# A change to a kernel

A Trainium2 kernel in raw Bass. Each change is traced through the code before it is run; then its result is given, and at the end why.

## The inputs

The reference program's inputs, by name, type and shape:

~~~text
dense_ctx: float32 [1024, 16]
ids: int32 [1024, 32]
tbl_0: float32 [12500, 16]
tbl_1: float32 [12500, 16]
tbl_2: float32 [12500, 16]
tbl_3: float32 [12500, 16]
tbl_4: float32 [125000, 16]
tbl_5: float32 [1000, 16]
tbl_6: float32 [1000, 16]
tbl_7: float32 [12500, 16]
tbl_8: float32 [125000, 16]
tbl_9: float32 [125000, 16]
tbl_10: float32 [1250, 16]
tbl_11: float32 [1000, 16]
tbl_12: float32 [1250, 16]
tbl_13: float32 [125000, 16]
tbl_14: float32 [1000, 16]
tbl_15: float32 [1000, 16]
tbl_16: float32 [1250, 16]
tbl_17: float32 [1000, 16]
tbl_18: float32 [1000, 16]
tbl_19: float32 [125000, 16]
tbl_20: float32 [1250, 16]
tbl_21: float32 [1250, 16]
tbl_22: float32 [1250, 16]
tbl_23: float32 [1250, 16]
tbl_24: float32 [1000, 16]
tbl_25: float32 [125000, 16]
tbl_26: float32 [1250, 16]
tbl_27: float32 [125000, 16]
tbl_28: float32 [1250, 16]
tbl_29: float32 [1250, 16]
tbl_30: float32 [12500, 16]
tbl_31: float32 [1000, 16]
W_top1: float32 [272, 512]
b_top1: float32 [512]
W_top2: float32 [512, 256]
b_top2: float32 [256]
W_top3: float32 [256, 1]
L0_rec_W0: float32 [128, 1024]
L0_rec_b0: float32 [128]
L0_rec_W1: float32 [128, 2048]
L0_rec_b1: float32 [128]
L0_rec_W2: float32 [128, 2048]
L0_rec_b2: float32 [128]
~~~

## The kernel

This version passes the check below.

~~~python
import concourse.bass as bass
from concourse import mybir
from contextlib import ExitStack
FIELDS = 32
EMBED = 16
BATCH = 1024
MAPS = 128
HALF = MAPS // 2
GROUPS = 4
SAMPLES = 32
CHUNKS = BATCH // SAMPLES
COLS = SAMPLES * EMBED
PER_GROUP = SAMPLES // GROUPS
TILES = FIELDS * HALF // 128
BLOCK = 4
BLOCKS = TILES // BLOCK
PAIR = 2
PAIRS = TILES // PAIR
STEP = 8
SHIFTS = [[0, 8, 12, 16], [8, 16, 20, 24], [4, 20, 24, 28], [12, 28, 32, 36]]
assert all(SHIFTS[q + 1][b] == SHIFTS[q][b] + STEP for q in (0, 2) for b in range(BLOCKS))
MID = BLOCK
MIDN = FIELDS // 2
MID_HH, MID_LH, MID_HL = (slice(q * FIELDS, q * FIELDS + MIDN) for q in (1, 2, 3))
COPIES = 3
ROWS = COPIES * FIELDS
DENSE = 16
HID1, HID2 = 512, 256
BLOCKS1, BLOCKS2 = HID1 // 128, HID2 // 128
PARTS = 3
DENSE_LH, DENSE_HL = slice(0, DENSE), slice((PARTS - 1) * DENSE, PARTS * DENSE)
EARLY = 3
LOADED = 16 * 2
TOP_LOADS = 7
KIND = ["P", "W", "D", "P", "W", "D", "P", "W"]
ORDER = {k: [g for g in range(PAIRS) if KIND[g] == k] for k in "WPD"}
MAKE = {1: [0, 1, 2, 3, 4, ("low", 2), 5, 6, 7, ("low", 5)],
        2: [0, 1, 2, 3, 4, ("low", 2), 5, 6, 7, ("low", 5)]}
USE = {1: [1, 0, 4, 2, 3, 7, 5, 6],
       2: [1, 0, 4, 2, 3, 7, 5, 6]}
SPLIT = [g for g in range(PAIRS) if KIND[g] != "W"]
L0_PAIRS = 2
NW, NP, ND = (len(ORDER[k]) for k in "WPD")
WRING, PRING, DRING = 4, 3, 2
W_CHUNK = 2 * NW + L0_PAIRS
assert W_CHUNK % WRING == 0 and 2 * NP % PRING == 0 and 2 * ND % DRING == 0
def shift(k, quarter):
    return SHIFTS[quarter][k // BLOCK] + k % BLOCK
def in_block(g):
    return g * PAIR // BLOCK
def last_made(layer, block=None):
    return [g for g in MAKE[layer] if not isinstance(g, tuple) and block in (None, in_block(g))][-1]
def first_of_block(layer, g):
    return [h for h in MAKE[layer] if not isinstance(h, tuple) and in_block(h) == in_block(g)][0] == g
def is_last(c):
    return isinstance(c, int) and c == CHUNKS - 1
def whole0(c, g):
    return g if isinstance(c, int) and c == 0 else L0_PAIRS + W_CHUNK * (c - 1) + NW + g
def number(layer, c, g):
    kind, j = KIND[g], ORDER[KIND[g]].index(g)
    if kind == "W":
        before = 0 if layer == 1 else NW + (0 if is_last(c) else L0_PAIRS)
        return L0_PAIRS + W_CHUNK * c + before + j
    n = NP if kind == "P" else ND
    return 2 * n * c + (layer - 1) * n + j
def slot0(c, g):
    return (g if isinstance(c, int) and c == 0 else L0_PAIRS + NW + g) % WRING
def slot(layer, c, g):
    kind = KIND[g]
    at_zero = number(layer, CHUNKS - 1 if is_last(c) else 0, g)
    return at_zero % {"W": WRING, "P": PRING, "D": DRING}[kind]
def wait(eng, semaphore, count):
    if not (isinstance(count, int) and count < 1):
        eng.wait_ge(semaphore, count)
def dlrm_tower(nc, tables, ids, field_base, dense_t, w0a, w0b, w0ma, w0mb,
               w1_whole, w1_split, w2_whole, w2_split,
               bias0, bias1, bias2, wt1, bt1, wt2, bt2, wt3, out):
    fp32 = mybir.dt.float32
    fp32r = mybir.dt.float32r
    i32 = mybir.dt.int32
    ALU = mybir.AluOpType
    ACT = mybir.ActivationFunctionType
    AX = mybir.AxisListType
    ctx = ExitStack()
    with ctx:
        def sb(name, shape, dt=fp32):
            return ctx.enter_context(nc.sbuf_tensor(name, shape, dt))
        def sem(name):
            return ctx.enter_context(nc.semaphore(name))
        scratch = nc.dram_tensor("x_scratch", [CHUNKS, ROWS, COLS], fp32, kind="Internal")
        ids_sb = sb("ids_sb", [128, CHUNKS * PER_GROUP], i32)
        base_sb = sb("base_sb", [128, 1])
        rows_sb = sb("rows_sb", [128, CHUNKS * PER_GROUP], i32)
        rows_now = [sb(f"rows_now{s}", [128, PER_GROUP], i32) for s in range(2)]
        gathered = [sb(f"gathered{s}", [128, PER_GROUP * EMBED]) for s in range(2)]
        xsh, xsh_at = [], []
        for s in range(2):
            xsh.append(sb(f"xsh{s}", [128, TILES, COLS]))
            xsh_at.append(nc.sbuf_base - TILES * COLS * 4)
        xall = [sb(f"xall{s}", [128, COLS]) for s in range(2)]
        whole = [sb(f"whole{s}", [128, PAIR, COLS]) for s in range(WRING)]
        pfull = sb("pfull", [128, PRING, PAIR, COLS])
        phigh = [sb(f"phigh{s}", [128, PAIR, COLS], fp32r) for s in range(PRING)]
        plow = [sb(f"plow{s}", [128, PAIR, COLS], fp32r) for s in range(PRING)]
        dhigh = [sb(f"dhigh{s}", [128, PAIR, COLS], fp32r) for s in range(DRING)]
        dlow = [sb(f"dlow{s}", [128, PAIR, COLS], fp32r) for s in range(DRING)]
        midfull = sb("midfull", [128, COLS])
        midhigh = sb("midhigh", [128, COLS], fp32r)
        zmid = sb("zmid", [128, COLS], fp32r)
        kept01 = [sb(f"kept01{s}", [128, COLS]) for s in range(2)]
        kept2 = [sb(f"kept2{s}", [128, COLS]) for s in range(2)]
        pool01 = sb("pool01", [128, BATCH])
        pool2 = sb("pool2", [128, BATCH])
        w0ma_sb = sb("w0ma_sb", [128, MAPS])
        w0mb_sb = sb("w0mb_sb", [128, MAPS])
        w0 = sb("w0", [128, BLOCK, MAPS])
        w0m = sb("w0m", [128, MAPS])
        wmid = sb("wmid", [128, MAPS], fp32r)
        ww = {n: sb(f"w{n}_whole", [128, PAIR * NW, MAPS]) for n in (1, 2)}
        wh = {n: sb(f"w{n}_high", [128, PAIR * len(SPLIT), MAPS], fp32r) for n in (1, 2)}
        wl = {n: sb(f"w{n}_low", [128, PAIR * len(SPLIT), MAPS], fp32r) for n in (1, 2)}
        bias = [sb(f"bias{n}_sb", [128, 1]) for n in range(3)]
        wt1_sb = sb("wt1_sb", [128, 2, HID1])
        wt1d_sb = sb("wt1d_sb", [PARTS * DENSE, HID1])
        dense_sb = sb("dense_sb", [PARTS * DENSE, BATCH])
        bt1_sb = sb("bt1_sb", [128, HID1 // 128])
        wt2_sb = sb("wt2_sb", [128, HID1 // 128, HID2])
        bt2_sb = sb("bt2_sb", [128, HID2 // 128])
        wt3_sb = sb("wt3_sb", [128, HID2 // 128])
        parts = [nc.alloc_sbuf_tensor_at(f"parts{s}", [128, n, COLS], fp32r, offset=xsh_at[s])
                 for s, n in enumerate((15, 4))]
        def spare(s, first, tiles):
            return parts[s][:, first:first + tiles, :]
        wt1_high, wt1_low = spare(0, 0, 2), spare(0, 2, 2)
        wt2_high, wt2_low = (spare(0, t, 2).rearrange("p t (v j) -> p (t v) j", v=2)
                             for t in (4, 6))
        dense_parts = spare(0, 8, 2).rearrange("p t n -> p (t n)")[0:PARTS * DENSE, :]
        wt1d_parts = spare(0, 10, 1)[0:PARTS * DENSE, 0, :]
        pool_high, pool_low = ([spare(0, t, 2), spare(1, t - 11, 2)] for t in (11, 13))
        hid2 = xsh[1][:, 12:12 + 2 * BLOCKS2, :].rearrange("p (m h) n -> p m (h n)", h=2)
        hid1_full = pfull[:, :, :, :].rearrange("p s t n -> p (s t) n")
        FULL_RING = PAIR * PRING
        hid1_high = [[dhigh[m // PAIR][:, m % PAIR, :] for m in range(BLOCKS1)],
                     [phigh[m // PAIR][:, m % PAIR, :] for m in range(BLOCKS1)]]
        hid1_low = [[dlow[m // PAIR][:, m % PAIR, :] for m in range(BLOCKS1)],
                    [plow[m // PAIR][:, m % PAIR, :] for m in range(BLOCKS1)]]
        flat = pfull[:, :, :, :].rearrange("p s t n -> p (s t n)")
        n_split = PAIR * len(SPLIT) * MAPS
        wraw = {n: flat[:, (n - 1) * n_split:n * n_split].rearrange("p (t m) -> p t m", m=MAPS)
                for n in (1, 2)}
        w0a_sb = whole[2][:, 0, :].rearrange("p (t m) -> p t m", m=MAPS)
        w0b_sb = whole[2][:, 1, :].rearrange("p (t m) -> p t m", m=MAPS)
        y_sb = whole[3][0:1, :, :].rearrange("p t n -> p (t n)")
        banks = ctx.enter_context(nc.psum_tensor("banks", [128, 8, COLS], fp32))
        y0, y1, y2 = (banks[:, n, :] for n in range(3))
        h1, h2 = (banks[:, n, :] for n in range(3, 5))
        xps = banks[:, 5, :]
        dfull = banks[:, 6:8, :]
        HID1_BANKS = [[0, 3, 5, 1], [6, 7, 4, 2]]
        HID2_BANKS = [[0, 3], [5, 1]]
        Y_BANKS = [6, 7]
        ids_loaded = sem("ids_loaded")
        rows_ready = sem("rows_ready")
        rows_staged = sem("rows_staged")
        gather_done = [sem(f"gather_done{s}") for s in range(2)]
        scratch_written = [sem(f"scratch_written{s}") for s in range(2)]
        xall_loaded = [sem(f"xall_loaded{s}") for s in range(2)]
        xsh_loaded = [[sem(f"xsh_loaded{s}_{b}") for b in range(BLOCKS)] for s in range(2)]
        w0_loaded = sem("w0_loaded")
        w12_loaded = sem("w12_loaded")
        bias_loaded = sem("bias_loaded")
        top_loaded = sem("top_loaded")
        w0_ready = sem("w0_ready")
        weights_staged = sem("weights_staged")
        high_weights = sem("high_weights")
        low_weights = sem("low_weights")
        xps_ready = sem("xps_ready")
        made = {k: sem(f"made_{k}") for k in "WPD"}
        high = {k: sem(f"high_{k}") for k in "PD"}
        low = {k: sem(f"low_{k}") for k in "PD"}
        used = {k: sem(f"used_{k}") for k in "WPD"}
        zeroed = sem("zeroed")
        mid_full = sem("mid_full")
        mid_rounded = sem("mid_rounded")
        mid_high = sem("mid_high")
        mid_low = sem("mid_low")
        y0_ready = sem("y0_ready")
        h1_ready = sem("h1_ready")
        h2_ready = sem("h2_ready")
        kept0_ready = sem("kept0_ready")
        kept1_ready = sem("kept1_ready")
        kept2_ready = sem("kept2_ready")
        pooled01 = sem("pooled01")
        pooled2 = sem("pooled2")
        top_high = sem("top_high")
        top_low = sem("top_low")
        hid1_psum = sem("hid1_psum")
        hid1_rounded = sem("hid1_rounded")
        hid1_ready = sem("hid1_ready")
        hid2_psum = sem("hid2_psum")
        hid2_ready = sem("hid2_ready")
        y_psum = sem("y_psum")
        y_ready = sem("y_ready")
        y_stored = sem("y_stored")
        def shifted_rows(first):
            return bass.AP(tensor=scratch, offset=first * COLS,
                           ap=[[ROWS * COLS, CHUNKS], [STEP * COLS, 2],
                               [COLS, FIELDS], [1, BLOCK * COLS]])
        every_quarter = bass.AP(tensor=scratch, offset=0,
                                ap=[[ROWS * COLS, CHUNKS], [0, GROUPS], [COLS, FIELDS], [1, COLS]])
        block = ctx.enter_context(nc.Block())
        def all_copies(j):
            return bass.AP(tensor=scratch, offset=j * PER_GROUP * EMBED,
                           ap=[[ROWS * COLS, CHUNKS], [COLS, FIELDS], [FIELDS * COLS, COPIES],
                               [1, PER_GROUP * EMBED]])
        TOP_SPLITS = {
            "dense": [(dense_sb[:, :], dense_parts, dense_parts, DENSE_HL)],
            "wt1d": [(wt1d_sb[:, :], wt1d_parts, wt1d_parts, DENSE_LH)],
            "wt1": [(wt1_sb[:, :, :], wt1_high, wt1_low, slice(0, 128))],
            "pool of half 0": [(pool01[:, 0:COLS], pool_high[0][:, 0, :], pool_low[0][:, 0, :], slice(0, 128)),
                               (pool2[:, 0:COLS], pool_high[0][:, 1, :], pool_low[0][:, 1, :], slice(0, 128))],
            "wt2": [(wt2_sb[:, :, :], wt2_high, wt2_low, slice(0, 128))],
            "pool of half 1": [(pool01[:, COLS:], pool_high[1][:, 0, :], pool_low[1][:, 0, :], slice(0, 128)),
                               (pool2[:, COLS:], pool_high[1][:, 1, :], pool_low[1][:, 1, :], slice(0, 128))],
        }
        def splits_done(name):
            return list(TOP_SPLITS).index(name) + 1
        def out_ready(eng, layer, c):
            g = USE[layer][-1]
            eng.wait_ge(used[KIND[g]], number(layer, c, g) + 1)
        @block.sync
        def _(sp):
            sp.dma_start(ids_sb[:, :], ids).then_inc(ids_loaded, 16)
            sp.dma_start(base_sb[:, :], field_base).then_inc(ids_loaded, 16)
            def feed(c, s, i, first=False):
                sp.wait_ge(gather_done[s], 16 * PER_GROUP * (i + 1))
                for j in range(GROUPS):
                    sp.dma_start(
                        all_copies(j)[c],
                        gathered[s][j * FIELDS:(j + 1) * FIELDS, :].unsqueeze(1)
                        .to_broadcast([FIELDS, COPIES, PER_GROUP * EMBED]),
                    ).then_inc(scratch_written[s], 16)
                sp.wait_ge(scratch_written[s], 16 * GROUPS * (i + 1))
                for b in range(BLOCKS):
                    if not first:
                        g = last_made(2, b)
                        sp.wait_ge(made[KIND[g]], number(2, c - 2, g) + 1)
                    if b == 0:
                        sp.dma_start(xall[s][:, :], every_quarter[c]).then_inc(xall_loaded[s], 16)
                    for q in range(0, GROUPS, 2):
                        sp.dma_start(
                            xsh[s][q * FIELDS:(q + 2) * FIELDS, b * BLOCK:(b + 1) * BLOCK, :],
                            shifted_rows(SHIFTS[q][b])[c],
                        ).then_inc(xsh_loaded[s][b], 16)
            for s in range(2):
                feed(s, s, 0, first=True)
            with sp.Fori(1, CHUNKS // 2) as i:
                for s in range(2):
                    feed(2 * i + s, s, i)
            sp.wait_ge(y_ready, 2)
            sp.dma_start(out.rearrange("b one -> one b"), y_sb).then_inc(y_stored, 16)
            sp.wait_ge(y_stored, 16)
        @block.gpsimd
        def _(pool):
            def stage_rows(c, s):
                nc.gpsimd.tensor_copy(rows_now[s][:, :], rows_sb[:, bass.ds(c * PER_GROUP, PER_GROUP)]
                                      ).then_inc(rows_staged, 1)
                pool.wait_ge(rows_staged, 1)
                pool.sem_inc(rows_staged, -1)
            def gather(s, n):
                pool.indirect_dma_start(
                    out=gathered[s][:, n * EMBED:(n + 1) * EMBED], out_offset=None,
                    in_=tables,
                    in_offset=bass.IndirectOffsetOnAxis(ap=rows_now[s][:, n:n + 1], axis=0),
                ).then_inc(gather_done[s], 16)
            def take_low(layer, c, g):
                n, k = number(layer, c, g), slot(layer, c, g)
                pool.wait_ge(high["P"], n + 1)
                wait(pool, used["P"], n - PRING + 1)
                nc.gpsimd.tensor_tensor(plow[k][:, :, :], pfull[:, k, :, :], phigh[k][:, :, :],
                                        ALU.subtract).then_inc(low["P"], 1)
            def take_mid_low(c):
                pool.wait_ge(mid_high, c + 1)
                wait(pool, y0_ready, c)
                nc.gpsimd.tensor_tensor(zmid[:, :], midfull[:, :], midhigh[:, :],
                                        ALU.subtract).then_inc(mid_low, 1)
            half = PER_GROUP // 2
            share = {1: [2, 1, 1], 2: [2, 1, 1]}
            def free_buffer(s, i):
                pool.wait_ge(scratch_written[s], 16 * GROUPS * (i + 1))
            def chunk(c, s, i):
                for layer, ahead, first in ((1, 2, half), (2, 3, 0)):
                    gathers = not (isinstance(c, int) and c + ahead >= CHUNKS)
                    to = s if ahead == 2 else 1 - s
                    if gathers and first == 0:
                        free_buffer(to, i + s)
                        stage_rows(c + ahead, to)
                    n = first
                    for j, g in enumerate(ORDER["P"]):
                        take_low(layer, c, g)
                        if layer == 1 and j == NP - 1 and not is_last(c):
                            take_mid_low(c + 1)
                        for _ in range(share[layer][j] if gathers else 0):
                            gather(to, n)
                            n += 1
            pool.wait_ge(rows_ready, 1)
            for s in range(2):
                stage_rows(s, s)
                for n in range(PER_GROUP):
                    gather(s, n)
            free_buffer(0, 0)
            stage_rows(2, 0)
            for n in range(half):
                gather(0, n)
            take_mid_low(0)
            for s in range(2):
                chunk(s, s, 0)
            with pool.Fori(1, CHUNKS // 2 - 2) as i:
                for s in range(2):
                    chunk(2 * i + s, s, i)
            for c in range(CHUNKS - 4, CHUNKS):
                chunk(c, c % 2, c // 2)
        @block.scalar
        def _(act):
            act.dma_start(w0a_sb, w0a).then_inc(w0_loaded, 16)
            act.dma_start(w0b_sb, w0b).then_inc(w0_loaded, 16)
            act.dma_start(w0ma_sb[MID_HH, :], w0ma).then_inc(w0_loaded, 16)
            act.dma_start(w0mb_sb[MID_HH, :], w0mb).then_inc(w0_loaded, 16)
            for n, b in enumerate((bias0, bias1, bias2)):
                act.dma_start(bias[n][:, :], b).then_inc(bias_loaded, 16)
            for n, w in ((1, w1_split), (2, w2_split)):
                act.dma_start(wraw[n], w).then_inc(weights_staged, 16)
            for n, w in ((1, w1_whole), (2, w2_whole)):
                act.dma_start(ww[n][:, :, :], w).then_inc(w12_loaded, 16)
            act.wait_ge(w0_ready, GROUPS + 2)
            act.wait_ge(zeroed, 3)
            nc.scalar.copy(wmid[MID_HH, :], w0m[MID_HH, :])
            nc.scalar.copy(wmid[MID_HL, :], w0m[MID_HH, :]).then_inc(high_weights, 1)
            act.wait_ge(weights_staged, 2 * 16)
            for n in (1, 2):
                nc.scalar.copy(wh[n][:, :, :], wraw[n]).then_inc(high_weights, 1)
            top = [(wt1_sb[:, :, :], wt1[0:2 * 128, :].rearrange("(t p) n -> p t n", p=128)),
                   (wt1d_sb[:, :], wt1[2 * 128:2 * 128 + DENSE, :].unsqueeze(0)
                    .to_broadcast([PARTS, DENSE, HID1])),
                   (dense_sb[:, :], dense_t.unsqueeze(0).to_broadcast([PARTS, DENSE, BATCH])), (bt1_sb[:, :], bt1),
                   (wt2_sb[:, :, :], wt2.rearrange("(t p) n -> p t n", p=128)),
                   (bt2_sb[:, :], bt2), (wt3_sb[:, :], wt3)]
            act.wait_ge(bias_loaded, 3 * 16)
            def relu(dst, src, b):
                return nc.scalar.activation(dst, src, ACT.Relu, bias=b)
            def copy_x(c, s, i):
                act.wait_ge(xall_loaded[s], 16 * (i + 1))
                if not (isinstance(c, int) and c == 0):
                    act.wait_ge(made["W"], whole0(c - 1, L0_PAIRS - 1) + 1)
                nc.scalar.copy(xps, xall[s][:, :]).then_inc(xps_ready, 1)
            def take_high(layer, c, g):
                kind, n, k = KIND[g], number(layer, c, g), slot(layer, c, g)
                full = pfull[:, k, :, :] if kind == "P" else dfull
                act.wait_ge(made[kind], n + 1)
                wait(act, used[kind], n - (PRING if kind == "P" else DRING) + 1)
                nc.scalar.copy((phigh if kind == "P" else dhigh)[k][:, :, :], full
                               ).then_inc(high[kind], 1)
            def take_mid_high(c):
                act.wait_ge(mid_full, c + 1)
                nc.scalar.copy(midhigh[MID_HL, :], midfull[MID_HL, :]).then_inc(mid_rounded, 1)
                act.wait_ge(mid_rounded, c + 1)
                nc.scalar.copy(midfull[MID_LH, :], midhigh[MID_HL, :])
                nc.scalar.copy(midfull[MID_HH, :], midhigh[MID_HL, :]).then_inc(mid_high, 1)
            def after_layer0(c, s):
                act.wait_ge(y0_ready, c + 1)
                if not (isinstance(c, int) and c == 0):
                    g = last_made(1)
                    act.wait_ge(made[KIND[g]], number(1, c - 1, g) + 1)
                relu(h1[0:HALF, :], y0[HALF:MAPS, :], bias[0][HALF:MAPS, :])
                relu(h1[HALF:MAPS, :], y0[HALF:MAPS, :], bias[0][HALF:MAPS, :]).then_inc(h1_ready, 1)
                wait(act, pooled01, c - 1)
                relu(kept01[s][0:HALF, :], y0[0:HALF, :], bias[0][0:HALF, :]).then_inc(kept0_ready, 1)
            def after_layer2(c, s):
                out_ready(act, 2, c)
                wait(act, pooled2, c - 1)
                relu(kept2[s][:, :], y2, bias[2][:, :]).then_inc(kept2_ready, 1)
            def round_top(name):
                for x, high_part, _, _ in TOP_SPLITS[name]:
                    rounding = nc.scalar.copy(high_part, x)
                rounding.then_inc(top_high, 1)
            def hidden1(n, m):
                b = n * BLOCKS1 + m
                act.wait_ge(hid1_psum, b + 1)
                wait(act, hid1_ready, b - FULL_RING + 1)
                bank = banks[:, HID1_BANKS[n][m], :]
                relu(hid1_full[:, b % FULL_RING, :], bank, bt1_sb[:, m:m + 1])
                relu(hid1_high[n][m], bank, bt1_sb[:, m:m + 1]).then_inc(hid1_rounded, 1)
            def chunk(c, s, i, first=False, last=False):
                if last:
                    act.wait_ge(top_loaded, TOP_LOADS * 16)
                    g = last_made(2)
                    act.wait_ge(made[KIND[g]], number(2, c - 1, g) + 1)
                    round_top("dense")
                take_high(1, c, SPLIT[0])
                if last:
                    round_top("wt1d")
                    round_top("wt1")
                if not last:
                    copy_x(c + 1, 1 - s, i + s)
                for g in SPLIT[1:3]:
                    take_high(1, c, g)
                if not first:
                    after_layer2(c - 1, 1 - s)
                if last:
                    act.wait_ge(pooled01, CHUNKS // 2)
                    act.wait_ge(pooled2, CHUNKS // 2)
                    round_top("pool of half 0")
                take_high(1, c, SPLIT[3])
                take_high(1, c, SPLIT[4])
                if not last:
                    take_mid_high(c + 1)
                out_ready(act, 1, c)
                relu(h2[0:HALF, :], y1[0:HALF, :], bias[1][0:HALF, :])
                relu(h2[HALF:MAPS, :], y1[0:HALF, :], bias[1][0:HALF, :]).then_inc(h2_ready, 1)
                take_high(2, c, SPLIT[0])
                relu(kept01[s][HALF:MAPS, :], y1[HALF:MAPS, :], bias[1][HALF:MAPS, :]
                     ).then_inc(kept1_ready, 1)
                for g in SPLIT[1:3]:
                    take_high(2, c, g)
                if not last:
                    after_layer0(c + 1, 1 - s)
                for g in SPLIT[3:]:
                    take_high(2, c, g)
            copy_x(0, 0, 0)
            take_mid_high(0)
            after_layer0(0, 0)
            for s in range(2):
                chunk(s, s, 0, first=s == 0)
            for dst, src in top:
                act.dma_start(dst, src).then_inc(top_loaded, 16)
            with act.Fori(1, CHUNKS // 2 - 1) as i:
                for s in range(2):
                    chunk(2 * i + s, s, i)
            for s in range(2):
                chunk(CHUNKS - 2 + s, s, CHUNKS // 2 - 1, last=s == 1)
            after_layer2(CHUNKS - 1, 1)
            round_top("wt2")
            for n in range(2):
                for m in range(BLOCKS1):
                    hidden1(n, m)
                    if n == 0 and m == 0:
                        act.wait_ge(pooled01, CHUNKS)
                        act.wait_ge(pooled2, CHUNKS)
                        round_top("pool of half 1")
            for n in range(2):
                for m in range(BLOCKS2):
                    act.wait_ge(hid2_psum, n * BLOCKS2 + m + 1)
                    relu(hid2[:, m, n * COLS:(n + 1) * COLS], banks[:, HID2_BANKS[n][m], :],
                         bt2_sb[:, m:m + 1]).then_inc(hid2_ready, 1)
            for n in range(2):
                act.wait_ge(y_psum, n + 1)
                nc.scalar.copy(y_sb[:, n * COLS:(n + 1) * COLS], banks[0:1, Y_BANKS[n], :]).then_inc(y_ready, 1)
        @block.vector
        def _(dve):
            dve.wait_ge(ids_loaded, 2 * 16)
            nc.vector.tensor_scalar(rows_sb[:, :], ids_sb[:, :], base_sb[:, 0:1], None,
                                    ALU.add).then_inc(rows_ready, 1)
            dve.wait_ge(w0_loaded, 4 * 16)
            nc.vector.tensor_copy(w0[0:FIELDS, 0, :], w0a_sb[0:FIELDS, 0, :]).then_inc(w0_ready, 1)
            for q in range(1, GROUPS):
                part = slice(q * FIELDS, (q + 1) * FIELDS)
                nc.vector.tensor_tensor(w0[part, 0, :], w0a_sb[part, 0, :], w0b_sb[part, 0, :],
                                        ALU.add).then_inc(w0_ready, 1)
            nc.vector.tensor_tensor(w0[:, 1:BLOCK, :], w0a_sb[:, 1:BLOCK, :], w0b_sb[:, 1:BLOCK, :],
                                    ALU.add).then_inc(w0_ready, 1)
            nc.vector.tensor_tensor(w0m[MID_HH, :], w0ma_sb[MID_HH, :], w0mb_sb[MID_HH, :],
                                    ALU.add).then_inc(w0_ready, 1)
            nc.vector.memset(midfull[:, :], 0.0).then_inc(zeroed, 1)
            nc.vector.memset(midhigh[:, :].bitcast(fp32), 0.0).then_inc(zeroed, 1)
            nc.vector.memset(wmid[:, :].bitcast(fp32), 0.0).then_inc(zeroed, 1)
            dve.wait_ge(high_weights, 1)
            nc.vector.tensor_tensor(wmid[MID_LH, :], w0m[MID_HH, :], wmid[MID_HH, :],
                                    ALU.subtract).then_inc(low_weights, 1)
            for n in (1, 2):
                dve.wait_ge(high_weights, 1 + n)
                nc.vector.tensor_tensor(wl[n][:, :, :], wraw[n], wh[n][:, :, :],
                                        ALU.subtract).then_inc(low_weights, 1)
            def twice(t):
                return t.unsqueeze(1).to_broadcast([128, PAIR, COLS])
            def make(layer, c, s, g):
                kind, n, k = KIND[g], number(layer, c, g), slot(layer, c, g)
                if kind == "W":
                    wait(dve, used["W"], n - WRING + 1)
                    dst = whole[k][:, :, :]
                elif kind == "P":
                    wait(dve, low["P"], n - PRING + 1)
                    dst = pfull[:, k, :, :]
                else:
                    wait(dve, low["D"], n)
                    dst = dfull
                nc.vector.tensor_tensor(dst, xsh[s][:, g * PAIR:(g + 1) * PAIR, :],
                                        twice(h1 if layer == 1 else h2), ALU.mult
                                        ).then_inc(made[kind], 1)
            def take_low(layer, c, g):
                n, k = number(layer, c, g), slot(layer, c, g)
                dve.wait_ge(high["D"], n + 1)
                wait(dve, used["D"], n - DRING + 1)
                nc.vector.tensor_tensor(dlow[k][:, :, :], dfull, dhigh[k][:, :, :],
                                        ALU.subtract).then_inc(low["D"], 1)
            def layer0_mid(c, s, i):
                dve.wait_ge(xsh_loaded[s][MID // BLOCK], LOADED * (i + 1))
                wait(dve, mid_low, c)
                if isinstance(c, int) and c == 0:
                    dve.wait_ge(zeroed, 3)
                nc.vector.tensor_tensor(midfull[MID_HL, :], xsh[s][MID_HH, MID, :], xps[MID_HH, :],
                                        ALU.mult).then_inc(mid_full, 1)
            def layer0(c, s, i):
                at_start = isinstance(c, int) and c == 0
                dve.wait_ge(xps_ready, c + 1)
                if not at_start:
                    layer0_mid(c, s, i)
                dve.wait_ge(xsh_loaded[s][0], LOADED * (i + 1))
                for g in range(L0_PAIRS):
                    n = whole0(c, g)
                    wait(dve, used["W"], n - WRING + 1)
                    nc.vector.tensor_tensor(whole[slot0(c, g)][:, :, :],
                                            xsh[s][:, g * PAIR:(g + 1) * PAIR, :], twice(xps),
                                            ALU.mult).then_inc(made["W"], 1)
                if at_start:
                    layer0_mid(c, s, i)
            def pool_kept2(c, s):
                dve.wait_ge(kept2_ready, c + 1)
                nc.vector.tensor_reduce(pool2[:, bass.ds(c * SAMPLES, SAMPLES)],
                                        kept2[s][:, :].rearrange("p (b e) -> p b e", e=EMBED),
                                        axis=AX.X, op=ALU.add).then_inc(pooled2, 1)
            def pool_kept01(c, s):
                dve.wait_ge(kept0_ready, c + 1)
                dve.wait_ge(kept1_ready, c + 1)
                nc.vector.tensor_reduce(pool01[:, bass.ds(c * SAMPLES, SAMPLES)],
                                        kept01[s][:, :].rearrange("p (b e) -> p b e", e=EMBED),
                                        axis=AX.X, op=ALU.add).then_inc(pooled01, 1)
            def take_top_low(name):
                dve.wait_ge(top_high, splits_done(name))
                for x, high_part, low_part, rows in TOP_SPLITS[name]:
                    taking = nc.vector.tensor_tensor(low_part[rows], x[rows], high_part[rows],
                                                     ALU.subtract)
                taking.then_inc(top_low, 1)
            def hidden1_low(n, m):
                b = n * BLOCKS1 + m
                dve.wait_ge(hid1_rounded, b + 1)
                nc.vector.tensor_tensor(hid1_low[n][m], hid1_full[:, b % FULL_RING, :],
                                        hid1_high[n][m], ALU.subtract).then_inc(hid1_ready, 1)
            def chunk(c, s, i, first=False, last=False):
                for layer, h_ready in ((1, h1_ready), (2, h2_ready)):
                    dve.wait_ge(h_ready, c + 1)
                    for step in MAKE[layer]:
                        if isinstance(step, tuple):
                            take_low(layer, c, step[1])
                            continue
                        if layer == 1 and first_of_block(1, step):
                            dve.wait_ge(xsh_loaded[s][in_block(step)], LOADED * (i + 1))
                        make(layer, c, s, step)
                    if layer == 1 and not last:
                        layer0(c + 1, 1 - s, i + s)
                    if layer == 1 and not first:
                        pool_kept2(c - 1, 1 - s)
                        pool_kept01(c - 1, 1 - s)
                    if layer == 1 and last:
                        for name in ("dense", "wt1d", "wt1", "pool of half 0"):
                            take_top_low(name)
            layer0(0, 0, 0)
            for s in range(2):
                chunk(s, s, 0, first=s == 0)
            with dve.Fori(1, CHUNKS // 2 - 1) as i:
                for s in range(2):
                    chunk(2 * i + s, s, i)
            for s in range(2):
                chunk(CHUNKS - 2 + s, s, CHUNKS // 2 - 1, last=s == 1)
            pool_kept01(CHUNKS - 1, 1)
            pool_kept2(CHUNKS - 1, 1)
            take_top_low("wt2")
            for n in range(2):
                for m in range(BLOCKS1):
                    hidden1_low(n, m)
                    if n == 0 and m == 0:
                        take_top_low("pool of half 1")
        @block.tensor
        def _(pe):
            def contract(layer, c, y):
                for g in USE[layer]:
                    kind, n, k = KIND[g], number(layer, c, g), slot(layer, c, g)
                    start, stop = g == USE[layer][0], g == USE[layer][-1]
                    if kind == "W":
                        pe.wait_ge(made["W"], n + 1)
                        j = ORDER["W"].index(g) * PAIR
                        terms = [(ww[layer][:, j + t, :], whole[k][:, t, :]) for t in range(PAIR)]
                    else:
                        pe.wait_ge(low[kind], n + 1)
                        j = SPLIT.index(g) * PAIR
                        zh, zl = (phigh, plow) if kind == "P" else (dhigh, dlow)
                        terms = []
                        for t in range(PAIR):
                            terms += [(wh[layer][:, j + t, :], zh[k][:, t, :]),
                                      (wh[layer][:, j + t, :], zl[k][:, t, :]),
                                      (wl[layer][:, j + t, :], zh[k][:, t, :])]
                    for m, (w, z) in enumerate(terms):
                        last = nc.tensor.matmul(y, w, z, start=start and m == 0,
                                                stop=stop and m == len(terms) - 1)
                    last.then_inc(used[kind], 1)
            def layer0(c):
                wait(pe, kept0_ready, c)
                for g in range(L0_PAIRS):
                    pe.wait_ge(made["W"], whole0(c, g) + 1)
                    for t in range(PAIR):
                        last = nc.tensor.matmul(y0, w0[:, g * PAIR + t, :], whole[slot0(c, g)][:, t, :],
                                                start=g == 0 and t == 0, stop=False)
                    last.then_inc(used["W"], 1)
                pe.wait_ge(mid_low, c + 1)
                nc.tensor.matmul(y0, wmid[:, :], zmid[:, :], start=False, stop=True
                                 ).then_inc(y0_ready, 1)
            def hidden1(n, m):
                maps, bank = slice(m * 128, (m + 1) * 128), banks[:, HID1_BANKS[n][m], :]
                for t in range(2):
                    for w, x in ((wt1_high, pool_high), (wt1_high, pool_low), (wt1_low, pool_high)):
                        nc.tensor.matmul(bank, w[:, t, maps], x[n][:, t, :],
                                         start=t == 0 and w is wt1_high and x is pool_high, stop=False)
                nc.tensor.matmul(bank, wt1d_parts[:, maps], dense_parts[:, n * COLS:(n + 1) * COLS],
                                 start=False, stop=True).then_inc(hid1_psum, 1)
            def chunk(c, last=False):
                wait(pe, kept1_ready, c)
                contract(1, c, y1)
                if not last:
                    layer0(c + 1)
                else:
                    pe.wait_ge(top_low, splits_done("pool of half 0"))
                    pe.wait_ge(kept0_ready, CHUNKS)
                    for m in range(EARLY):
                        hidden1(0, m)
                wait(pe, kept2_ready, c)
                contract(2, c, y2)
            pe.wait_ge(w0_ready, GROUPS + 2)
            pe.wait_ge(low_weights, 1)
            layer0(0)
            pe.wait_ge(w12_loaded, 2 * 16)
            pe.wait_ge(low_weights, 3)
            for c in range(2):
                chunk(c)
            with pe.Fori(1, CHUNKS // 2 - 1) as i:
                for s in range(2):
                    chunk(2 * i + s)
            for s in range(2):
                chunk(CHUNKS - 2 + s, last=s == 1)
            pe.wait_ge(kept1_ready, CHUNKS)
            for m in range(EARLY, BLOCKS1):
                hidden1(0, m)
            pe.wait_ge(top_low, splits_done("pool of half 1"))
            for m in range(BLOCKS1):
                hidden1(1, m)
            for n in range(2):
                pe.wait_ge(hid1_ready, (n + 1) * BLOCKS1)
                for m in range(BLOCKS2):
                    maps, bank = slice(m * 128, (m + 1) * 128), banks[:, HID2_BANKS[n][m], :]
                    for k in range(BLOCKS1):
                        terms = [(wt2_high, hid1_high), (wt2_high, hid1_low), (wt2_low, hid1_high)]
                        for j, (w, x) in enumerate(terms):
                            last = nc.tensor.matmul(bank, w[:, k, maps], x[n][k],
                                                    start=k == 0 and j == 0,
                                                    stop=k == BLOCKS1 - 1 and j == PARTS - 1)
                    last.then_inc(hid2_psum, 1)
            for n in range(2):
                cols = slice(n * COLS, (n + 1) * COLS)
                pe.wait_ge(hid2_ready, (n + 1) * BLOCKS2)
                for k in range(BLOCKS2):
                    last = nc.tensor.matmul(banks[0:1, Y_BANKS[n], :], wt3_sb[:, k:k + 1], hid2[:, k, cols],
                                            start=k == 0, stop=k == BLOCKS2 - 1)
                last.then_inc(y_psum, 1)
def kernel(**inputs):
    import numpy as np
    import concourse.bacc as bacc
    from concourse.bass_utils import run_bass_kernel_spmd
    a = {k: np.asarray(v) for k, v in inputs.items()}
    tables = [a[f"tbl_{f}"] for f in range(FIELDS)]
    first_row = np.cumsum([0] + [t.shape[0] for t in tables[:-1]])
    ids = a["ids"].reshape(CHUNKS, GROUPS, PER_GROUP, FIELDS).transpose(1, 3, 0, 2)
    p = np.arange(128)[:, None]
    shifts = np.array([[shift(k, q) for k in range(TILES)] for q in range(GROUPS)])[p[:, 0] // FIELDS]
    field = (p % FIELDS + shifts) % FIELDS
    w0 = a["L0_rec_W0"].reshape(MAPS, FIELDS, FIELDS)
    own, other = np.broadcast_to(p % FIELDS, (128, BLOCK)), field[:, :BLOCK]
    mid = np.arange(MIDN)
    w1 = a["L0_rec_W1"].reshape(MAPS, FIELDS, HALF)
    w2 = a["L0_rec_W2"].reshape(MAPS, FIELDS, HALF)
    swap = np.r_[HALF:MAPS, 0:HALF]
    w1 = w1[swap][:, field, p % HALF].transpose(1, 2, 0)
    w2 = w2[:, field, p % HALF].transpose(1, 2, 0)
    whole_tiles = [g * PAIR + t for g in ORDER["W"] for t in range(PAIR)]
    split_tiles = [g * PAIR + t for g in SPLIT for t in range(PAIR)]
    arrays = {
        "tables": np.concatenate(tables, axis=0),
        "ids": ids.reshape(128, CHUNKS * PER_GROUP),
        "field_base": np.tile(first_row, GROUPS).astype(np.float32)[:, None],
        "dense_t": a["dense_ctx"].T,
        "w0a": w0[:, own, other].transpose(1, 2, 0),
        "w0b": w0[:, other, own].transpose(1, 2, 0),
        "w0ma": w0[:, mid, mid + MIDN].T,
        "w0mb": w0[:, mid + MIDN, mid].T,
        "w1_whole": w1[:, whole_tiles],
        "w1_split": w1[:, split_tiles],
        "w2_whole": w2[:, whole_tiles],
        "w2_split": w2[:, split_tiles],
        "bias0": a["L0_rec_b0"][:, None],
        "bias1": a["L0_rec_b1"][swap][:, None],
        "bias2": a["L0_rec_b2"][:, None],
        "wt1": a["W_top1"],
        "bt1": a["b_top1"].reshape(HID1 // 128, 128).T,
        "wt2": a["W_top2"],
        "bt2": a["b_top2"].reshape(HID2 // 128, 128).T,
        "wt3": a["W_top3"].reshape(HID2 // 128, 128).T,
    }
    nc = bacc.Bacc("TRN2", target_bir_lowering=False, num_devices=1)
    arrays = {f"in_{k}": np.ascontiguousarray(v) for k, v in arrays.items()}
    args = [nc.dram_tensor(k, v.shape, mybir.dt.from_np(v.dtype), kind="ExternalInput").ap()
            for k, v in arrays.items()]
    args.append(nc.dram_tensor("out_y", (BATCH, 1), mybir.dt.float32, kind="ExternalOutput").ap())
    dlrm_tower(nc, *args)
    return run_bass_kernel_spmd(nc, [arrays], core_ids=[0]).results[0]["out_y"]
~~~

## The check

Each version is built for the chip and then run in the instruction-level simulator with its race detector on. The run must end, and the outputs must be finite and agree with the reference within bounds. A version can fail by a data race, a semaphore race, a deadlock, NaN or inf, wrong values, a read of memory that it has not written, or a refusal by the build. The simulator fills memory that was never written with NaN and refuses most reads of bytes that still belong to an earlier tile.

## Change 1, to the kernel above

~~~diff
--- before.py
+++ after.py
@@ -213,15 +213,17 @@
             return bass.AP(tensor=scratch, offset=j * PER_GROUP * EMBED,
                            ap=[[ROWS * COLS, CHUNKS], [COLS, FIELDS], [FIELDS * COLS, COPIES],
                                [1, PER_GROUP * EMBED]])
+        def pools(n, a, b):
+            return [(x[:, n * COLS + a:n * COLS + b], pool_high[n][:, t, a:b], pool_low[n][:, t, a:b],
+                     slice(0, 128)) for t, x in enumerate((pool01, pool2))]
         TOP_SPLITS = {
             "dense": [(dense_sb[:, :], dense_parts, dense_parts, DENSE_HL)],
             "wt1d": [(wt1d_sb[:, :], wt1d_parts, wt1d_parts, DENSE_LH)],
             "wt1": [(wt1_sb[:, :, :], wt1_high, wt1_low, slice(0, 128))],
-            "pool of half 0": [(pool01[:, 0:COLS], pool_high[0][:, 0, :], pool_low[0][:, 0, :], slice(0, 128)),
-                               (pool2[:, 0:COLS], pool_high[0][:, 1, :], pool_low[0][:, 1, :], slice(0, 128))],
+            "pool of half 0": pools(0, 0, COLS),
             "wt2": [(wt2_sb[:, :, :], wt2_high, wt2_low, slice(0, 128))],
-            "pool of half 1": [(pool01[:, COLS:], pool_high[1][:, 0, :], pool_low[1][:, 0, :], slice(0, 128)),
-                               (pool2[:, COLS:], pool_high[1][:, 1, :], pool_low[1][:, 1, :], slice(0, 128))],
+            "pool of half 1": pools(1, 0, COLS - SAMPLES),
+            "pool of the last chunk": pools(1, COLS - SAMPLES, COLS),
         }
         def splits_done(name):
             return list(TOP_SPLITS).index(name) + 1
@@ -254,6 +256,14 @@
                         ).then_inc(xsh_loaded[s][b], 16)
             for s in range(2):
                 feed(s, s, 0, first=True)
+            top = [(wt1_sb[:, :, :], wt1[0:2 * 128, :].rearrange("(t p) n -> p t n", p=128)),
+                   (wt1d_sb[:, :], wt1[2 * 128:2 * 128 + DENSE, :].unsqueeze(0)
+                    .to_broadcast([PARTS, DENSE, HID1])),
+                   (dense_sb[:, :], dense_t.unsqueeze(0).to_broadcast([PARTS, DENSE, BATCH])), (bt1_sb[:, :], bt1),
+                   (wt2_sb[:, :, :], wt2.rearrange("(t p) n -> p t n", p=128)),
+                   (bt2_sb[:, :], bt2), (wt3_sb[:, :], wt3)]
+            for dst, src in top:
+                sp.dma_start(dst, src).then_inc(top_loaded, 16)
             with sp.Fori(1, CHUNKS // 2) as i:
                 for s in range(2):
                     feed(2 * i + s, s, i)
@@ -339,12 +349,6 @@
             act.wait_ge(weights_staged, 2 * 16)
             for n in (1, 2):
                 nc.scalar.copy(wh[n][:, :, :], wraw[n]).then_inc(high_weights, 1)
-            top = [(wt1_sb[:, :, :], wt1[0:2 * 128, :].rearrange("(t p) n -> p t n", p=128)),
-                   (wt1d_sb[:, :], wt1[2 * 128:2 * 128 + DENSE, :].unsqueeze(0)
-                    .to_broadcast([PARTS, DENSE, HID1])),
-                   (dense_sb[:, :], dense_t.unsqueeze(0).to_broadcast([PARTS, DENSE, BATCH])), (bt1_sb[:, :], bt1),
-                   (wt2_sb[:, :, :], wt2.rearrange("(t p) n -> p t n", p=128)),
-                   (bt2_sb[:, :], bt2), (wt3_sb[:, :], wt3)]
             act.wait_ge(bias_loaded, 3 * 16)
             def relu(dst, src, b):
                 return nc.scalar.activation(dst, src, ACT.Relu, bias=b)
@@ -424,6 +428,8 @@
                     take_high(2, c, g)
                 if not last:
                     after_layer0(c + 1, 1 - s)
+                if last:
+                    round_top("wt2")
                 for g in SPLIT[3:]:
                     take_high(2, c, g)
             copy_x(0, 0, 0)
@@ -431,22 +437,24 @@
             after_layer0(0, 0)
             for s in range(2):
                 chunk(s, s, 0, first=s == 0)
-            for dst, src in top:
-                act.dma_start(dst, src).then_inc(top_loaded, 16)
             with act.Fori(1, CHUNKS // 2 - 1) as i:
                 for s in range(2):
                     chunk(2 * i + s, s, i)
             for s in range(2):
                 chunk(CHUNKS - 2 + s, s, CHUNKS // 2 - 1, last=s == 1)
+            g = last_made(2)
+            act.wait_ge(made[KIND[g]], number(2, CHUNKS - 1, g) + 1)
+            act.wait_ge(pooled01, CHUNKS - 1)
+            act.wait_ge(pooled2, CHUNKS - 1)
+            round_top("pool of half 1")
             after_layer2(CHUNKS - 1, 1)
-            round_top("wt2")
             for n in range(2):
                 for m in range(BLOCKS1):
-                    hidden1(n, m)
-                    if n == 0 and m == 0:
+                    if n == 0 and m == 1:
                         act.wait_ge(pooled01, CHUNKS)
                         act.wait_ge(pooled2, CHUNKS)
-                        round_top("pool of half 1")
+                        round_top("pool of the last chunk")
+                    hidden1(n, m)
             for n in range(2):
                 for m in range(BLOCKS2):
                     act.wait_ge(hid2_psum, n * BLOCKS2 + m + 1)
@@ -557,7 +565,7 @@
                         make(layer, c, s, step)
                     if layer == 1 and not last:
                         layer0(c + 1, 1 - s, i + s)
-                    if layer == 1 and not first:
+                    if layer == 1 and not first and not last:
                         pool_kept2(c - 1, 1 - s)
                         pool_kept01(c - 1, 1 - s)
                     if layer == 1 and last:
@@ -571,14 +579,16 @@
                     chunk(2 * i + s, s, i)
             for s in range(2):
                 chunk(CHUNKS - 2 + s, s, CHUNKS // 2 - 1, last=s == 1)
+            pool_kept2(CHUNKS - 2, 0)
+            pool_kept01(CHUNKS - 2, 0)
+            take_top_low("wt2")
+            take_top_low("pool of half 1")
             pool_kept01(CHUNKS - 1, 1)
             pool_kept2(CHUNKS - 1, 1)
-            take_top_low("wt2")
+            take_top_low("pool of the last chunk")
             for n in range(2):
                 for m in range(BLOCKS1):
                     hidden1_low(n, m)
-                    if n == 0 and m == 0:
-                        take_top_low("pool of half 1")
         @block.tensor
         def _(pe):
             def contract(layer, c, y):
@@ -648,7 +658,7 @@
             pe.wait_ge(kept1_ready, CHUNKS)
             for m in range(EARLY, BLOCKS1):
                 hidden1(0, m)
-            pe.wait_ge(top_low, splits_done("pool of half 1"))
+            pe.wait_ge(top_low, splits_done("pool of the last chunk"))
             for m in range(BLOCKS1):
                 hidden1(1, m)
             for n in range(2):
~~~

### Trace

1. The hunks, in order.
- `pools(n, a, b)` builds pool splits. "pool of half 1" becomes columns 0:480 of its half, and a new seventh entry takes 480:512.
- SP now issues the seven `top` loads after the first two feeds; the list leaves ACT.
- ACT's last chunk rounds "wt2" before `SPLIT[3:]`.
- ACT's tail rounds "pool of half 1" before `after_layer2(CHUNKS - 1, 1)`, and the last chunk's columns before `hidden1(0, 1)`.
- DVE's last chunk skips pooling chunk 30. The tail pools 30, takes two lows, pools 31, then takes the last low.
- PE waits for the seventh `top_low`.

2. Shapes of `pools`. COLS is 512 and SAMPLES 32. `pools(1, 0, 480)` reads `pool01[:, 512:992]` and writes `pool_high[1][:, 0, 0:480]`; t = 1 does so for `pool2`. The last entry reads 992:1024. Chunk c pools into columns 32c to 32c+31, so chunk 30 ends at 991 and chunk 31 fills 992:1024. The two pieces cover the half exactly, and `pools(0, 0, 512)` equals the old entry. Operands are SBUF fp32 inputs and fp32r outputs with full partitions, all starting at partition 0.

3. `top` loads on SP. Destinations (`wt1_sb`, `wt1d_sb`, `dense_sb`, `bt1_sb`, `wt2_sb`, `bt2_sb`, `wt3_sb`) are dedicated buffers with no earlier reader or writer, so starting sooner overwrites nothing. Seven increments of 16 give 112, and `act.wait_ge(top_loaded, TOP_LOADS * 16)` demands all of them, which is the only safe value by the Trainium skill's DMA page (a partial count does not say which bytes landed). No load casts, so SP is a legal issuer. ACT no longer names `top` anywhere.

4. Split numbering. `splits_done` gives dense 1, wt1d 2, wt1 3, half 0 4, wt2 5, half 1 6, last chunk 7. ACT's rounding order: dense, wt1d, wt1, half 0, then wt2 in layer 2, half 1 in the tail, last chunk before m = 1. DVE takes the same order. Each count therefore means the named split.

5. "wt2" early: is its memory free? High goes to tiles 4 and 5 of `xsh[0]`, low to 6 and 7. The last reader of `xsh[0]` is chunk 30's layer 2. At the start of the last chunk ACT waits for `made` of `last_made(2)` for c-1 = 30. The last feed, c = 31, goes to `xsh[1]`. `top_loaded` was waited in the same place. Free and loaded.

6. "pool of half 1" early: `pool_high[1]` lies on `xsh[1]` tiles 0 and 1, `pool_low[1]` on 2 and 3, and chunk 31 uses `xsh[1]`. Could ACT overwrite tiles still being multiplied? `last_made(2)` is 7, kind W. NW = 3, W_CHUNK = 8; `number(2, 31, 7)` = 2 + 248 + 3 + 2 = 255, so the wait is for 256. W makes total 2 + 31*8 + 6 = 256: exactly the final one. The multiply for g = 7 is the last in `MAKE[2]`, and the Trainium skill calls VectorE's queue strict FIFO, with the next op held until the pipe drains; so its increment stands behind tiles 0 to 3. DVE writes the low tiles itself, after `top_high` 6. `hid2` is tiles 12 to 15, apart.

7. Are the source columns written? ACT waits `pooled01` and `pooled2` at 31, meaning chunks 0 to 30. Chunk 31's later reduction writes 992:1024, outside 512:992, even if it runs beside DVE's or ACT's reading. For the last split ACT waits 32 on both. DVE's reads of the columns it wrote follow `top_high`, which follows those waits.

8. Buffers of the delayed pooling. Chunk 30 sits in `kept01[0]` and `kept2[0]`; no chunk 32 exists to overwrite them. Chunk 31 writes `kept01[1]` after `wait(act, pooled01, c - 1)` = 30: chunks 0 to 29, and 29 is pooled in DVE's chunk 30. `after_layer2(30)` waits `pooled2` at 29, already met. `after_layer2(31)` needs 30, met by the wait for 31 before it.

9. Deadlock in the tail. DVE, chunk 31 layer 1: makes, then lows 1 to 4. "pool of half 0" needs `after_layer2(30)`, which needs PE's chunk 30 only, and pooled counts of 16. Layer 2: `take_low(2, 31, 5)` needs ACT's `take_high` of `SPLIT[3]` = 5; ACT's "wt2" before it waits for nothing. DVE then pools 30: `kept2_ready` 31 comes from `after_layer2(30)`, `kept0_ready` and `kept1_ready` 31 from chunk 30. It takes wt2 (`top_high` 5 present). ACT meanwhile waits for 256 and 31, both reachable without ACT, and rounds to 6. DVE takes 6. ACT runs `after_layer2(31)` after PE's contraction, giving `kept2_ready` 32; DVE pools to 32. ACT runs `hidden1(0, 0)`, whose `hid1_psum` 1 comes from PE's early group; then it sees 32 and rounds to 7. DVE reaches 7, then `hidden1_low(0, 0)`. For b = 6 ACT wants `hid1_ready` 1, available. No cycle.

10. PE's later banks. `hidden1(1, m)` writes banks 6, 7, 4, 2. Bank 2 is `y2`, read by `after_layer2(31)`; bank 4 is `h2`, banks 6 and 7 `dfull`. `top_low` 7 stands on DVE after its wait for `kept2_ready` 32 and after all makes and lows of layer 2. Had PE waited at 6, bank 2 would be open; it waits at 7. It also covers both column pieces, and ACT's high parts through `top_high` 7. `hidden1(0, 3)` writes bank 1 after `kept1_ready` 32, and the earlier `h2` reads precede that increment on ACT.

11. `hidden1(0, 0)` on ACT writes `pfull` and `dhigh[0]`. `out_ready(act, 2, 31)` inside `after_layer2` waits for PE's last group, g = 6, and PE's groups up to and including it waited for every low. No reader remains.

12. Weighing. No step left an open access. The riskiest new one is ACT's early write to `pool_high[1]` over `xsh[1]`; `act.wait_ge(made[KIND[g]], number(2, CHUNKS - 1, g) + 1)`, value 256, closes it. Next is bank 2, closed by `splits_done("pool of the last chunk")`. The forecast is a pass.

Verdict before the run: it passes the check (chance of passing: 92 in 100).

### Result

The version passed the check.

## Why change 1 passed

A near version failed with a data race:

~~~text
RaceCondition: Single-core race (core 0)
READ(wt2_sb) without proper synchronization with prior op WRITE(wt2_sb) that updates top_loaded to 80, but this READ only waited on top_loaded >= 0. The prior op is SDMA packets on HWDGE queue of Activation (qActDynamicHW) engines 0,1,2,3,4,5,6,7,8,9,10,11,12,13,14,15 (#15 on engine 0).
Prior Instruction I-854 : ACT DMACopy out=[dt.float32@wt2_sb_set:[[1024, 128], [256, 4], [1, 256]]] in=[dt.float32@in_wt2_set:[[256, 128], [32768, 4], [1, 256]]] queue=qActDynamicHW mode=Copy oob_is_err=True cce_op=AluOpType.bypass single_packet=False ant_dge_precooked=True  update:S[top_loaded]+=16
[cut]
~~~

From that version to this one (the hunks that bear on the fault; 7 others are left out):

~~~diff
--- before.py
+++ after.py
@@ -39,6 +39,4 @@
 USE = {1: [1, 0, 4, 2, 3, 7, 5, 6],
        2: [1, 0, 4, 2, 3, 7, 5, 6]}
-ACT1 = [0, "x", 2, 3, "k2", 5, 6, "mid"]
-ACT2 = [0, "k1", 2, 3, "L0", 5, 6]
 SPLIT = [g for g in range(PAIRS) if KIND[g] != "W"]
 L0_PAIRS = 2
@@ -257,4 +257,12 @@
             for s in range(2):
                 feed(s, s, 0, first=True)
+            top = [(wt1_sb[:, :, :], wt1[0:2 * 128, :].rearrange("(t p) n -> p t n", p=128)),
+                   (wt1d_sb[:, :], wt1[2 * 128:2 * 128 + DENSE, :].unsqueeze(0)
+                    .to_broadcast([PARTS, DENSE, HID1])),
+                   (dense_sb[:, :], dense_t.unsqueeze(0).to_broadcast([PARTS, DENSE, BATCH])), (bt1_sb[:, :], bt1),
+                   (wt2_sb[:, :, :], wt2.rearrange("(t p) n -> p t n", p=128)),
+                   (bt2_sb[:, :], bt2), (wt3_sb[:, :], wt3)]
+            for dst, src in top:
+                sp.dma_start(dst, src).then_inc(top_loaded, 16)
             with sp.Fori(1, CHUNKS // 2) as i:
                 for s in range(2):
@@ -342,10 +350,4 @@
             for n in (1, 2):
                 nc.scalar.copy(wh[n][:, :, :], wraw[n]).then_inc(high_weights, 1)
-            top = [(wt1_sb[:, :, :], wt1[0:2 * 128, :].rearrange("(t p) n -> p t n", p=128)),
-                   (wt1d_sb[:, :], wt1[2 * 128:2 * 128 + DENSE, :].unsqueeze(0)
-                    .to_broadcast([PARTS, DENSE, HID1])),
-                   (dense_sb[:, :], dense_t.unsqueeze(0).to_broadcast([PARTS, DENSE, BATCH])), (bt1_sb[:, :], bt1),
-                   (wt2_sb[:, :, :], wt2.rearrange("(t p) n -> p t n", p=128)),
-                   (bt2_sb[:, :], bt2), (wt3_sb[:, :], wt3)]
             act.wait_ge(bias_loaded, 3 * 16)
             def relu(dst, src, b):
@@ -394,22 +396,41 @@
                 relu(hid1_high[n][m], bank, bt1_sb[:, m:m + 1]).then_inc(hid1_rounded, 1)
             def chunk(c, s, i, first=False, last=False):
-                for a in ACT1:
-                    if isinstance(a,int): take_high(1, c, a)
-                    elif a=="x":
-                        if not last: copy_x(c + 1, 1 - s, i + s)
-                    elif a=="k2":
-                        if not first: after_layer2(c - 1, 1 - s)
-                    elif a=="mid":
-                        if not last: take_mid_high(c + 1)
+                if last:
+                    act.wait_ge(top_loaded, TOP_LOADS * 16)
+                    g = last_made(2)
+                    act.wait_ge(made[KIND[g]], number(2, c - 1, g) + 1)
+                    round_top("dense")
+                take_high(1, c, SPLIT[0])
+                if last:
+                    round_top("wt1d")
+                    round_top("wt1")
+                if not last:
+                    copy_x(c + 1, 1 - s, i + s)
+                for g in SPLIT[1:3]:
+                    take_high(1, c, g)
+                if not first:
+                    after_layer2(c - 1, 1 - s)
+                if last:
+                    act.wait_ge(pooled01, CHUNKS // 2)
+                    act.wait_ge(pooled2, CHUNKS // 2)
+                    round_top("pool of half 0")
+                take_high(1, c, SPLIT[3])
+                take_high(1, c, SPLIT[4])
+                if not last:
+                    take_mid_high(c + 1)
                 out_ready(act, 1, c)
                 relu(h2[0:HALF, :], y1[0:HALF, :], bias[1][0:HALF, :])
                 relu(h2[HALF:MAPS, :], y1[0:HALF, :], bias[1][0:HALF, :]).then_inc(h2_ready, 1)
-                for a in ACT2:
-                    if isinstance(a,int): take_high(2, c, a)
-                    elif a=="k1":
-                        relu(kept01[s][HALF:MAPS, :], y1[HALF:MAPS, :], bias[1][HALF:MAPS, :]
-                             ).then_inc(kept1_ready, 1)
-                    elif a=="L0":
-                        if not last: after_layer0(c + 1, 1 - s)
+                take_high(2, c, SPLIT[0])
+                relu(kept01[s][HALF:MAPS, :], y1[HALF:MAPS, :], bias[1][HALF:MAPS, :]
+                     ).then_inc(kept1_ready, 1)
+                for g in SPLIT[1:3]:
+                    take_high(2, c, g)
+                if not last:
+                    after_layer0(c + 1, 1 - s)
+                if last:
+                    round_top("wt2")
+                for g in SPLIT[3:]:
+                    take_high(2, c, g)
             copy_x(0, 0, 0)
             take_mid_high(0)
@@ -417,6 +438,4 @@
             for s in range(2):
                 chunk(s, s, 0, first=s == 0)
-            for dst, src in top:
-                act.dma_start(dst, src).then_inc(top_loaded, 16)
             with act.Fori(1, CHUNKS // 2 - 1) as i:
                 for s in range(2):
@@ -424,13 +443,17 @@
             for s in range(2):
                 chunk(CHUNKS - 2 + s, s, CHUNKS // 2 - 1, last=s == 1)
+            g = last_made(2)
+            act.wait_ge(made[KIND[g]], number(2, CHUNKS - 1, g) + 1)
+            act.wait_ge(pooled01, CHUNKS - 1)
+            act.wait_ge(pooled2, CHUNKS - 1)
+            round_top("pool of half 1")
             after_layer2(CHUNKS - 1, 1)
-            round_top("wt2")
             for n in range(2):
                 for m in range(BLOCKS1):
-                    hidden1(n, m)
-                    if n == 0 and m == 0:
+                    if n == 0 and m == 1:
                         act.wait_ge(pooled01, CHUNKS)
                         act.wait_ge(pooled2, CHUNKS)
-                        round_top("pool of half 1")
+                        round_top("pool of the last chunk")
+                    hidden1(n, m)
             for n in range(2):
                 for m in range(BLOCKS2):
~~~

The change moves the seven `top` loads to SP and brings `round_top("wt2")` forward into layer 2 of ACT's last chunk. The read of `wt2_sb` is therefore where the order could most easily have broken. `act.wait_ge(top_loaded, TOP_LOADS * 16)` stands at the head of that same chunk and demands 112, the full total of seven loads. It precedes every `round_top` on ACT, and DVE's lows follow through `top_high`.

The near version has no such wait. Its ACT chunk runs the `ACT1` and `ACT2` lists, and its tail calls `round_top("wt2")` with nothing on `top_loaded`. The message names the write I-854 to `wt2_sb`, which brings `top_loaded` to 80 as the fifth load, and a READ that "only waited on top_loaded >= 0". The reading instruction is cut off; it is likely ACT's copy in `round_top("wt2")`. If so, both that load and that read sit on ACT, and issue order did not help.

The message asks for proper synchronization with that load, and by the Trainium skill's DMA page a completion semaphore's value below the full count does not show that the data has landed.

The other new overlap, `pool_high[1]` on `xsh[1]`, is closed by `act.wait_ge(made[KIND[g]], number(2, CHUNKS - 1, g) + 1)`, which comes to 256.

The trace in hindsight. Step 3 decided the case the near run tests: seven increments of 16 give 112, and ACT waits for all. Steps 6 and 10 closed the other new overlaps; 255, 256 and bank 2 recount correctly.

Step 6 is false in "with the next op held until the pipe drains": the vector page says an op that is not held starts earlier. The FIFO queue and the multiplies of the later pairs, between tiles 0 to 3 and pair 7, remain.

Step 9 is false in "needs PE's chunk 30 only": `after_layer2(30)` also waits for `pooled2` at 29, as step 8 says; DVE's chunk 29 supplies it.

The pass settles the doubts over deadlock and races in the simulator; a chip run is not run.

To carry over. When loads move to another queue and a consumer moves earlier, check that a wait for the full total of their shared semaphore still precedes the first read on the consuming engine.
